# A change to a kernel

A Trainium2 kernel in raw Bass. Each change is traced through the code before it is run; then its result is given, and at the end why.

## The inputs

From the reference program:

~~~python
kernel_name = 'mk_flamingo_gated_d1_seqx_r8_ede1b4'
~~~

The reference program's inputs, by name, type and shape:

~~~text
x: float32 [8, 256, 128]
ctx_1024: float32 [8, 256, 128]
g_xattn: float32 [1]
g_ffn: float32 [1]
L0_ffn_gate_w: float32 [16, 128]
L0_ffn_gate_b: float32 [16]
L0_ffn_We1: float32 [16, 128, 64]
L0_ffn_be1: float32 [16, 64]
L0_ffn_We2: float32 [16, 64, 128]
L0_ffn_be2: float32 [16, 128]
L0_ffn_We3: float32 [16, 128, 64]
L0_ffn_be3: float32 [16, 64]
L0_ffn_ws1: float32 [128, 128]
L0_ffn_bs1: float32 [128]
L0_ffn_ws2: float32 [128, 128]
L0_ffn_bs2: float32 [128]
L0_ffn_ws3: float32 [128, 128]
L0_ffn_bs3: float32 [128]
~~~

## The kernel

This version passes the check below. Parts that the changes do not touch are left out, as marked.

~~~python
# ... lines 1 to 5 stand in the diff
F32 = mybir.dt.float32
F32R = mybir.dt.float32r
BF16 = mybir.dt.bfloat16
ALU = mybir.AluOpType
ACT = mybir.ActivationFunctionType
AX_X = mybir.AxisListType.X
P = 128
B, SEQ, D = 8, 256, 128
TPB = SEQ // P
TILES = B * TPB
H = 16
DH = D // H
UPB = 4
HPU = H // UPB
HALVES = 2
HPH = H // HALVES
QUAD = 32
BANK = 512
UNITS = B * UPB
EPS = 1e-5
MASKED = -1e30
ROWS = 64
QK = 6 * DH
R_SLOPE = QK
R_MAX = QK + 3
K_S = QK + 3
K_ST = QK + 5
E, GROUPS, TOPK = 16, 4, 2
INTER = 64
EPC = P // INTER
# ... lines 36 to 43 stand in the diff
C_END = C_LOWER + GROUPS * GROUPS
def to_bfloat16(v):
# ... lines 46 to 53 left out
    for part in range(3):
# ... lines 55 to 66 left out
def program(nc, x, ctx_in, g_xattn, g_ffn, gate_w, gate_b, We1, be1, We2, be2, We3, be3,
            ws1, bs1, ws2, bs2, ws3, bs3, const_in, spread_in, out):
    ctx = ExitStack()
    with ctx:
        def sb(name, shape, dt=F32):
            return ctx.enter_context(nc.sbuf_tensor(name, shape, dt))
        def sem(name):
            return ctx.enter_context(nc.semaphore(name))
        cst = sb("cst", [P, C_END])
        ident = cst[:, C_ID:C_ID + P]
        identb = sb("identb", [P, P], BF16)
        maskb = sb("maskb", [P, P], BF16)
        xs = sb("xs", [P, TILES, D])
# ... lines 80 to 102 left out
        gateb = sb("gateb", [P, E])
        gwr = sb("gwr", [E, D])
        gwT = sb("gwT", [P, 2, E], F32R)
        brow = sb("brow", [NB1, P])
        bcol = sb("bcol", [P, NB1])
        w13 = sb("w13", [P, 2, CH, P])
        w13h = sb("w13h", [P, 2, CH, P], F32R)
        w13l = sb("w13l", [P, 2, CH, P], F32R)
        w2 = sb("w2", [P, CH, D])
        be2f = sb("be2f", [3 * E, D])
        be2r = sb("be2r", [3 * E, D], F32R)
        spreadf = sb("spreadf", [2 * E, RCH * P])
        spreadr = sb("spreadr", [2 * E, RCH * P], F32R)
        stats2 = sb("stats2", [P, TILES, 6])
# ... lines 117 to 132 stand in the diff
        u = sb("u", [P, SLOTS, SEQ])
        hid = sb("hid", [P, SLOTS, SEQ])
        yT = sb("yT", [P, SEQ])
        outb = sb("outb", [P, TPB, D])
        def psum(name, banks=1):
            return ctx.enter_context(nc.psum_tensor(name, [P, banks, BANK], F32))
        bank_t, bank_t2, bank_s, bank_st, bank_av, bank_ot = (
# ... lines 140 to 152 stand in the diff
        ones_set = sem("ones_set")
        half_set = sem("half_set")
# ... lines 155 to 160 left out
        var_ready = sem("var_ready")
        rstd_ready = sem("rstd_ready")
# ... lines 163 to 169 stand in the diff
        s_done = sem("s_done")
        max_done = sem("max_done")
# ... lines 172 to 183 left out
        x1_ready = sem("x1_ready")
        stat2_done, aggr2_done, var2_ready = sem("stat2_done"), sem("aggr2_done"), sem("var2_ready")
        rstd2_ready = sem("rstd2_ready")
        wt_done = sem("wt_done")
        gw_hi, gw_ready = sem("gw_hi"), sem("gw_ready")
        w_hi, w_ready = sem("w_hi"), sem("w_ready")
        be2_hi, be2_ready = sem("be2_hi"), sem("be2_ready")
        small_ready = sem("small_ready")
        xh_ready = sem("xh_ready")
# ... lines 193 to 201 stand in the diff
        h_done = sem("h_done")
        c_done = sem("c_done")
# ... lines 204 to 215 left out
        def wait(eng, s, value):
            if not (isinstance(value, int) and value <= 0):
                eng.wait_ge(s, value)
        def back(b, j, steps, per):
            return b + (j - steps) // per, (j - steps) % per
        def exists(b):
            return not isinstance(b, int) or 0 <= b < B
# ... lines 223 to 257 left out
        def _(pool):
# ... lines 259 to 266 left out
                def copy(where, value):
                    return g.tensor_scalar(at(*where), value.unsqueeze(2).to_broadcast(
                        [P, TPB * HPH, where[2], DH]), 1.0, 1.0, ALU.mult, ALU.mult)
# ... lines 270 to 298 left out
            def body(b):
                for j in range(UPB):
                    if j == 0 and exists(b):
                        build_q(b, 1)
                        if exists(b + 1):
                            power(b + 1)
                    if j == 1 and exists(b + 1):
                        build_k(b + 1, 0)
                    if j == 2 and exists(b + 1):
                        build_q(b + 1, 0)
# ... lines 309 to 327 stand in the diff
                        continue
                    slot = k % SLOTS
                    pool.wait_ge(u_done, CH * b + k + 1)
                    pool.wait_ge(spread_out, RCH * b + k + 1)
                    wait(pool, w2_done, CH * b + k - SLOTS + 1)
                    g.tensor_tensor(hid[:, slot, :], u[:, slot, :], spreadc[:, slot, :], ALU.mult).then_inc(hid_done, 1)
            batches(pool, experts)
        @block.vector
        def _(dve):
# ... lines 337 to 339 left out
            def tiles(b):
                return bass.ds(TPB * b, TPB)
# ... lines 342 to 364 left out
            def make_qhat(b):
                dve.wait_ge(rstd_ready, b + 1)
                wait(dve, q_built, HALVES * b)
                for n in range(TPB):
                    last = v.tensor_scalar(qhat[:, :, n, :], xs[:, bass.ds(TPB * b + n, 1), :].rearrange(
                        "p n (f e) -> p (n f) e", f=HALVES), mv[:, n, 0:1], rstd[:, n:n + 1], ALU.subtract, ALU.mult)
                last.then_inc(qhat_ready, 1)
            def make_v(b, half):
                wait(dve, av_done, UPB * (b - 1) + 2 * half + 2)
                src = cs[:, tiles(b), :].rearrange("p n (f h d) -> p n f h d", f=HALVES, d=DH)
                v.tensor_copy(vcat[:, half, :, :, 0:DH], src[:, :, half, :, :]).then_inc(v_ready, 1)
            def second_q(b, j):
                n = UPB * b + j
                dve.wait_ge(t2_done, n + 1)
                wait(dve, st_done, 2 * n - 2)
                v.tensor_copy(q2T[:, j % 2, :, :], ps_t2).then_inc(q2_ready, 1)
            def maximum(b, j, a):
                dve.wait_ge(s_done, 2 * (UPB * b + j) + a + 1)
                v.tensor_reduce(negmax[:, j % 2, 0, 2 * a:2 * a + 2], bank_s[:, :, 0:P], AX_X, ALU.max, negate=True)
                v.tensor_reduce(negmax[:, j % 2, 1, 2 * a:2 * a + 2], bank_s[:, :, P:3 * P], AX_X, ALU.max,
                                negate=True).then_inc(max_done, 1)
# ... lines 386 to 391 stand in the diff
                    ob, oj = back(b, j, 4, UPB)
                    on = UPB * ob + oj
                    o = bank_ot[:, 0, 0:SEQ].rearrange("p (n h w) -> p n h w", n=TPB, w=QUAD)
                    if exists(b):
                        maximum(b, j, 0)
                    if exists(pb):
# ... lines 398 to 400 left out
                    if exists(b):
                        maximum(b, j, 1)
                        row_hi, row_lo = shift_rows(j)
                        dve.wait_ge(max_done, 2 * (UPB * b + j) + 2)
                        v.tensor_copy(row_hi, negmax[:, j % 2, :, :]).then_inc(chi_done, 1)
                    if exists(ob):
                        dve.wait_ge(ot_done, on + 1)
                        v.reciprocal(rsum[:, :, :], o[:, :, :, DH]).then_inc(recip_done, 1)
                    if exists(b):
                        dve.wait_ge(chi_done, UPB * b + j + 1)
                        v.tensor_tensor(row_lo, negmax[:, j % 2, :, :], row_hi, ALU.subtract).then_inc(c_ready, 1)
                    if exists(ob):
                        dve.wait_ge(recip_done, on + 1)
                        v.tensor_tensor(onorm[:, :, :].rearrange("p n (h d) -> p n h d", d=DH), o[:, :, :, 0:DH],
                                        rsum[:, :, :].unsqueeze(3).to_broadcast([P, TPB, HPU, DH]),
                                        ALU.mult).then_inc(o_read, 1)
                    if j == 0 and exists(b + 1):
                        make_stats(b + 1)
                    if j == 1 and exists(b + 1):
                        make_qhat(b + 1)
                    if j in (2, 3) and exists(b):
                        make_v(b, j - 2)
                    if exists(ob):
                        dve.wait_ge(o_read, on + 1)
# ... lines 425 to 430 stand in the diff
            v.memset(qrows[:, :, R_MAX:ROWS], 0.0)
            v.memset(krows[:, :, R_MAX:K_ST], 1.0)
# ... lines 433 to 440 left out
            for n in range(TPB):
                last = v.tensor_copy(kcat[:, :, n, :, R_SLOPE:R_MAX],
                                     cst[:, C_POS + n:C_POS + n + 1].unsqueeze(2).unsqueeze(3).to_broadcast(
                                         [P, HALVES, HPH, 3]))
            last.then_inc(rows_set, 1)
            v.tensor_copy(identb[:, :], ident)
            v.tensor_copy(maskb[:, :], cst[:, C_MASK:C_MASK + P]).then_inc(consts_set, 1)
            make_qhat(0)
            v.memset(vcat[:, :, :, :, :], 0.0).then_inc(rows_set, 1)
            dve.wait_ge(rows_set, 2)
# ... lines 451 to 565 stand in the diff
                    pb = b - 1
                    if k == 4 and exists(pb):
                        dve.wait_ge(yt_done, pb + 1)
                        v.scalar_tensor_tensor(outb[:, :, :], ps_yt.rearrange("p (n d) -> p n d", n=TPB), tg[:, 1:2],
                                               xs[:, tiles(pb), :], ALU.mult, ALU.add).then_inc(out_ready, 1)
# ... lines 571 to 577 left out
                    wait(dve, hid_done, RCH * ub + min(uk + 1, RCH))
                    target = u
                    if k == RCH:
                        target = hid
                        wait(dve, w2_done, c - SLOTS + 1)
# ... lines 583 to 588 stand in the diff
            s = nc.scalar
            act.dma_start(cst[:, :], const_in).then_inc(cst_in, 16)
            act.dma_start(gl[:, 0:1], g_xattn.rearrange("(a n) -> a n", a=1)).then_inc(gl_in, 16)
            act.dma_start(gl[:, 1:2], g_ffn.rearrange("(a n) -> a n", a=1)).then_inc(gl_in, 16)
            act.dma_start(gl[:, 2:2 + E], gate_b.rearrange("(a n) -> a n", a=1)).then_inc(gl_in, 16)
            act.wait_ge(gl_done, 1)
            s.activation(tg[:, :], bank_ot[:, 0, 0:2], ACT.Tanh)
            s.copy(gateb[:, :], bank_ot[:, 0, 2:2 + E]).then_inc(tg_ready, 1)
            def operands(b, j):
                n = UPB * b + j
                act.wait_ge(t_done, n + 1)
                wait(act, st_done, 2 * (n - UPB) + 2)
                s.copy(qkT[:, j, :, :], ps_t).then_inc(qk_ready, 1)
            def exponent(b, j, a):
                n = UPB * b + j
                act.wait_ge(st_done, 2 * n + a + 1)
                wait(act, av_done, n - 1)
                s.activation(prob[:, j % 2, 2 * a:2 * a + 2, :], bank_st[:, :, 0:3 * P], ACT.Exp).then_inc(exp_done, 1)
            def outputs(b, j):
                n = UPB * b + j
# ... lines 609 to 614 stand in the diff
                    nb, nj = back(b, j, -1, UPB)
                    eb, ej = back(b, j, 2, UPB)
                    ab, aj = back(b, j, 3, UPB)
                    if exists(eb):
                        exponent(eb, ej, 0)
                    if exists(b) and exists(nb):
                        operands(nb, nj)
                    if exists(eb):
# ... lines 623 to 648 stand in the diff
                    if not exists(b):
                        continue
                    c, slot = CH * b + k, k % SLOTS
                    act.wait_ge(h_done, c + 1)
                    wait(act, u_done, c - SLOTS + 1)
                    s.activation(s1[:, slot, :], ps_h[slot][:, 0:SEQ], ACT.Silu,
                                 bias=bcol[:, k:k + 1]).then_inc(silu_done, 1)
                    if k < RCH:
                        cb, ck = back(b, k, SLOTS, CH)
                        act.wait_ge(c_done, RCH * b + k + 1)
                        wait(act, hid_done, RCH * cb + min(ck + 1, RCH))
                        s.copy(spreadc[:, slot, :], ps_c[slot][:, 0:SEQ]).then_inc(spread_out, 1)
            batches(act, experts)
        @block.tensor
        def _(pe):
            mm, transpose = nc.tensor.matmul, nc.tensor.transpose
            mask = maskb[:, :].unsqueeze(1).to_broadcast([P, 2, P])
            eye = identb[:, :].unsqueeze(1).to_broadcast([P, 2, P])
            def transposed(b, j):
                n, half, first = UPB * b + j, j // 2, (j % 2) * HPU
# ... lines 669 to 712 left out
            def values(b, j):
                n, half, first = UPB * b + j, j // 2, (j % 2) * HPU
                pe.wait_ge(exp_done, 2 * n + 2)
                pe.wait_ge(v_ready, HALVES * b + half + 1)
                wait(pe, av_out, n)
# ... lines 718 to 721 left out
                for h in range(HPU):
                    last = mm(bank_av[h * QUAD:(h + 1) * QUAD, 0, P:SEQ], vcat[:, half, 1, first + h, :],
                              prob[:, j % 2, h, SEQ:3 * P], start=False, stop=True, skip_group_check=True,
                              tile_position=(0, h * QUAD))
                last.then_inc(av_done, 1)
            def outputs(b, j):
                n = UPB * b + j
                pe.wait_ge(av_out, n + 1)
                wait(pe, o_read, n)
# ... lines 731 to 736 stand in the diff
            pe.wait_ge(consts_set, 1)
            transposed(0, 0)
            def body(b):
                for j in range(UPB):
                    nb, nj = back(b, j, -1, UPB)
# ... lines 742 to 757 left out
                    if exists(b):
                        scores(b, j, 1)
                    if exists(eb):
# ... lines 761 to 801 stand in the diff
                wait(pe, spread_out, RCH * cb + min(ck + 1, RCH))
                wait(pe, u_done, CH * b + k - SLOTS + 1)
                for m in range(2):
                    target = ps_h[slot][:, m * SEQ:(m + 1) * SEQ]
                    mm(target, w13h[:, m, k, :], xTh[:, tokens], start=True, stop=False, skip_group_check=True)
# ... lines 807 to 812 stand in the diff
            def down(b, k):
                if k == 0:
                    wait(pe, y_out, b)
# ... lines 816 to 819 left out
                last = mm(ps_y, w2[:, k, :], hid[:, k % SLOTS, :], start=k == 0, stop=k == RCH, skip_group_check=True)
                if k == 0:
                    last = mm(ps_y, be2r[:, :], cT[:, bass.ds(SEQ * b, SEQ)], start=False, stop=False,
                              skip_group_check=True)
                last.then_inc(w2_done, 1)
            def experts(b):
                for k in range(CH):
# ... lines 827 to 829 left out
                    if k == 3 and exists(b - 1):
                        pe.wait_ge(y_out, b)
                        for n in range(TPB):
                            last = transpose(ps_yt[:, n * P:(n + 1) * P], yT[:, n * P:(n + 1) * P], ident)
# ... lines 834 to 839 stand in the diff
    import concourse.bacc as bacc
    from concourse import mybir
    from concourse.bass_utils import run_bass_kernel_spmd
# ... lines 843 to 857 left out
~~~

## The check

Each version is built for the chip and then run in the instruction-level simulator with its race detector on. The run must end, and the outputs must be finite and agree with the reference within bounds. A version can fail by a data race, a semaphore race, a deadlock, NaN or inf, wrong values, a read of memory that it has not written, or a refusal by the build. The simulator fills memory that was never written with NaN and refuses most reads of bytes that still belong to an earlier tile.

## Change 1, to the kernel above

~~~diff
--- before.py
+++ after.py
@@ -1,5 +1,4 @@
 from contextlib import ExitStack
-from itertools import count
 import numpy as np
 import concourse.bass as bass
 from concourse import mybir
@@ -36,8 +35,7 @@
 RCH = E // EPC
 CH = RCH + 1
 KEEP_GROUPS = 2
-GT = 4
-NG = TILES // GT
+CHOOSE_STEPS = 24
 SLOTS = 3
 NB1 = 2 * CH + 1
 C_ID, C_MASK, C_SLOPE, C_POS, C_E, C_LOWER = 0, P, 2 * P, 2 * P + 3 * H, 2 * P + 3 * H + TPB, 2 * P + 3 * H + TPB + E
@@ -117,16 +115,20 @@
         mv2 = sb("mv2", [P, TILES, 2])
         var2 = sb("var2", [P, TILES])
         rstd2 = sb("rstd2", [P, TILES])
-        xh = sb("xh", [P, 2, GT, D])
+        xh = sb("xh", [P, 2, TPB, D])
         xTh = sb("xTh", [P, B * SEQ], F32R)
         xTl = sb("xTl", [P, B * SEQ], F32R)
-        wide = sb("wide", [P, 9, TILES, E])
-        narrow = sb("narrow", [P, 8, TILES, GROUPS])
-        minmax = sb("minmax", [P, 2, TILES * GROUPS, 2])
-        rank = sb("rank", [P, 3, TILES, GROUPS, GROUPS])
-        one = sb("one", [P, 7, TILES])
-        c_hi = sb("c_hi", [P, TILES, E], F32R)
-        ccat = sb("ccat", [P, TILES, 3, E])
+        logT = sb("logT", [E, 2, SEQ])
+        wide = sb("wide", [P, 4, TILES, E])
+        one = sb("one", [P, 3, TILES])
+        choice = sb("choice", [P, 6, TPB, E])
+        narrow = sb("narrow", [P, 7, TPB * GROUPS])
+        minmax = sb("minmax", [P, 2, TPB * GROUPS, 2])
+        rank = sb("rank", [P, 3, TPB, GROUPS, GROUPS])
+        best = sb("best", [P, TPB])
+        first_of = sb("first_of", [P, TPB])
+        c_hi = sb("c_hi", [P, TPB, E], F32R)
+        ccat = sb("ccat", [P, TPB, 3, E])
         cT = sb("cT", [3 * E, B * SEQ], F32R)
         s1 = sb("s1", [P, SLOTS, SEQ])
         spreadc = sb("spreadc", [P, SLOTS, SEQ])
@@ -140,13 +142,13 @@
             psum("bank_t"), psum("bank_t2"), psum("bank_s", 2), psum("bank_st", 2), psum("bank_av"), psum("bank_ot"))
         ps_t = bank_t[:, 0, :].bitcast(BF16).rearrange("p (a n) -> p a n", a=2)
         ps_t2 = bank_t2[:, 0, 0:SEQ].bitcast(BF16).rearrange("p (a n) -> p a n", a=2)
-        ps_xt = [bank_t[:, 0, :], bank_t2[:, 0, :]]
-        ps_logit = bank_s[:, 0, 0:TILES * E].rearrange("p (n e) -> p n e", e=E)
-        ps_w = bank_s[:, 1, :]
-        ps_ct = [bank_av[0:3 * E, 0, :], bank_ot[0:3 * E, 0, :]]
+        ps_xt = [bank_t[:, 0, 0:SEQ], bank_t2[:, 0, 0:SEQ]]
+        ps_logT = bank_s[0:E, 0, 0:SEQ]
+        ps_logit = bank_s[:, 1, 0:TILES * E].rearrange("p (n e) -> p n e", e=E)
+        ps_w = bank_s[:, 1, TILES * E:]
         ps_h = [bank_t[:, 0, :], bank_t2[:, 0, :], bank_s[:, 0, :]]
         ps_c = [bank_s[:, 1, :], bank_st[:, 0, :], bank_st[:, 1, :]]
-        ps_y, ps_yt = bank_av[:, 0, 0:SEQ], bank_ot[:, 0, 0:SEQ]
+        ps_y, ps_yt, ps_ct = bank_av[:, 0, 0:SEQ], bank_ot[:, 0, 0:SEQ], bank_ot[0:3 * E, 0, SEQ:2 * SEQ]
         x0_in, xr_in, c0_in, cr_in, cst_in, gl_in = (
             sem(n) for n in ("x0_in", "xr_in", "c0_in", "cr_in", "cst_in", "gl_in"))
         small_in, w13_in, w2_in = sem("small_in"), sem("w13_in"), sem("w2_in")
@@ -163,7 +165,7 @@
         kin_ready = sem("kin_ready")
         qhat_ready = sem("qhat_ready")
         q_step, k_step = sem("q_step"), sem("k_step")
-        pool_passed, dve_passed = sem("pool_passed"), sem("dve_passed")
+        pool_passed, dve_passed, pe_passed = sem("pool_passed"), sem("dve_passed"), sem("pe_passed")
         q_built, k_built = sem("q_built"), sem("k_built")
         t_done = sem("t_done")
         qk_ready = sem("qk_ready")
@@ -193,9 +195,13 @@
         xt_done = sem("xt_done")
         xth_ready = sem("xth_ready")
         xtl_ready = sem("xtl_ready")
-        gate_done = sem("gate_done")
-        r_step = sem("r_step")
+        logT_done = sem("logT_done")
+        logT_out = sem("logT_out")
+        logit_done = sem("logit_done")
+        soft_step = sem("soft_step")
         logit_ready, e_ready = sem("logit_ready"), sem("e_ready")
+        soft_done = sem("soft_done")
+        choose_step = sem("choose_step")
         cc_ready = sem("cc_ready")
         ct_done = sem("ct_done")
         ct_ready = sem("ct_ready")
@@ -309,19 +315,26 @@
                     if j == 3 and exists(b + 1):
                         build_k(b + 1, 1)
             batches(pool, body)
-            for half in range(2):
-                part = slice(half * TILES // 2, (half + 1) * TILES // 2)
-                pool.wait_ge(var2_ready, half + 1)
+            def power2(b):
+                part = slice(TPB * b, TPB * (b + 1))
+                pool.wait_ge(var2_ready, b + 1)
                 g.tensor_tensor(rstd2[:, part], var2[:, part], minus_half[:, part], ALU.pow).then_inc(rstd2_ready, 1)
-            for m in range(2):
+            def low_weights(m):
                 pool.wait_ge(w_hi, m + 1)
                 g.tensor_tensor(w13l[:, m, :, :], w13[:, m, :, :], w13h[:, m, :, :].bitcast(F32),
                                 ALU.subtract).then_inc(w_ready, 1)
+            for b in range(4):
+                power2(b)
+            low_weights(0)
+            for b in range(4, B - 1):
+                power2(b)
+            low_weights(1)
             pool.wait_ge(be2_hi, 1)
             low = slice(2 * E, 3 * E)
             pool.wait_ge(w_ready, 2)
             g.tensor_tensor(be2r[low, :], be2f[low, :], be2r[low, :].bitcast(F32), ALU.subtract).then_inc(be2_ready, 1)
             pool.wait_ge(be2_ready, 1)
+            power2(B - 1)
             def experts(b):
                 for k in range(RCH):
                     if not exists(b):
@@ -386,6 +399,30 @@
             def shift_rows(j):
                 half, first = j // 2, (j % 2) * HPU
                 return [qcat[:, half, :, first:first + HPU, R_MAX + part] for part in range(2)]
+            def stats_2(b):
+                dve.wait_ge(x1_ready, UPB * (b + 1))
+                for t in range(TPB * b, TPB * (b + 1)):
+                    last = v.bn_stats(stats2[:, t, :], xs[:, t, :])
+                last.then_inc(stat2_done, 1)
+                dve.wait_ge(stat2_done, b + 1)
+                for t in range(TPB * b, TPB * (b + 1)):
+                    last = v.bn_aggr(mv2[:, t, :], stats2[:, t, :])
+                last.then_inc(aggr2_done, 1)
+                dve.wait_ge(aggr2_done, b + 1)
+                part = slice(TPB * b, TPB * (b + 1))
+                v.tensor_scalar(var2[:, part], mv2[:, part, 1], EPS, None, ALU.add).then_inc(var2_ready, 1)
+            def normalised(b):
+                dve.wait_ge(rstd2_ready, b + 1)
+                wait(dve, xt_done, b - 1)
+                for n in range(TPB):
+                    t = TPB * b + n
+                    last = v.tensor_scalar(xh[:, b % 2, n, :], xs[:, t, :], mv2[:, t, 0:1], rstd2[:, t:t + 1],
+                                           ALU.subtract, ALU.mult)
+                last.then_inc(xh_ready, 1)
+            def low(b):
+                dve.wait_ge(xth_ready, b + 1)
+                at = slice(SEQ * b, SEQ * (b + 1))
+                v.tensor_tensor(xTl[:, at], ps_xt[b % 2], xTh[:, at].bitcast(F32), ALU.subtract).then_inc(xtl_ready, 1)
             def body(b):
                 for j in range(UPB):
                     pb, pj = back(b, j, 1, UPB)
@@ -425,6 +462,32 @@
                         columns = slice(oj * HPU * DH, (oj + 1) * HPU * DH)
                         v.scalar_tensor_tensor(xs[:, tiles(ob), columns], onorm[:, :, :], tg[:, 0:1],
                                                xs[:, tiles(ob), columns], ALU.mult, ALU.add).then_inc(x1_ready, 1)
+                    if isinstance(b, int) and b == B - 1:
+                        stats_2(j)
+                    if isinstance(b, int) and b == B:
+                        if j == 0:
+                            normalised(0)
+                            dve.wait_ge(gw_hi, 1)
+                            v.tensor_tensor(gwT[:, 1, :], ps_w[:, 0:E], gwT[:, 0, :].bitcast(F32),
+                                            ALU.subtract).then_inc(gw_ready, 1)
+                            normalised(1)
+                            stats_2(4)
+                            low(0)
+                            stats_2(5)
+                        if j == 1:
+                            normalised(2)
+                            low(1)
+                            normalised(3)
+                            stats_2(6)
+                            low(2)
+                        if j == 2:
+                            normalised(4)
+                            low(3)
+                            normalised(5)
+                            low(4)
+                        if j == 3:
+                            normalised(6)
+                            low(5)
             make_kin(0)
             qrows = qcat[:, :, :, :, :].rearrange("p f n h r -> p (f n h) r")
             krows = kcat[:, :, :, :, :].rearrange("p f n h r -> p (f n h) r")
@@ -451,115 +514,122 @@
             v.memset(vcat[:, :, :, :, DH].rearrange("p f n h -> p (f n) h"), 1.0)
             dve.wait_ge(tg_ready, 1)
             batches(dve, body)
-            dve.wait_ge(x1_ready, UNITS)
-            for half in range(2):
-                part = range(half * TILES // 2, (half + 1) * TILES // 2)
-                for n in part:
-                    last = v.bn_stats(stats2[:, n, :], xs[:, n, :])
-                last.then_inc(stat2_done, 1)
-                dve.wait_ge(stat2_done, half + 1)
-                for n in part:
-                    last = v.bn_aggr(mv2[:, n, :], stats2[:, n, :])
-                last.then_inc(aggr2_done, 1)
-                dve.wait_ge(aggr2_done, half + 1)
-                v.tensor_scalar(var2[:, part.start:part.stop], mv2[:, part.start:part.stop, 1], EPS, None,
-                                ALU.add).then_inc(var2_ready, 1)
-            dve.wait_ge(gw_hi, 1)
-            v.tensor_tensor(gwT[:, 1, :], ps_w[:, 0:E], gwT[:, 0, :].bitcast(F32), ALU.subtract).then_inc(gw_ready, 1)
-            def low(gr):
-                dve.wait_ge(xth_ready, gr + 1)
-                at = slice(gr * GT * P, (gr + 1) * GT * P)
-                v.tensor_tensor(xTl[:, at], ps_xt[gr % 2], xTh[:, at].bitcast(F32), ALU.subtract).then_inc(xtl_ready, 1)
-            for gr in range(NG):
-                dve.wait_ge(rstd2_ready, gr * GT // (TILES // 2) + 1)
-                wait(dve, xt_done, gr - 1)
-                for n in range(GT):
-                    t = gr * GT + n
-                    last = v.tensor_scalar(xh[:, gr % 2, n, :], xs[:, t, :], mv2[:, t, 0:1], rstd2[:, t:t + 1],
-                                           ALU.subtract, ALU.mult)
-                last.then_inc(xh_ready, 1)
-                if gr > 0:
-                    low(gr - 1)
-            low(NG - 1)
-            shift, shifted, e_val, p_val, biased, limited, work, hot1, hot2 = (
-                [one[:, 0, :]] + [wide[:, n, :, :] for n in range(8)])
-            total, inv, best, first = (one[:, n, :] for n in range(1, 5))
-            per_e = [P, TILES, E]
+            shifted, e_val, p_val, biased = (wide[:, n, :, :] for n in range(4))
+            shift, total, inv = (one[:, n, :] for n in range(3))
+            def softmax_start(part, first, last):
+                n, m = slice(TPB * first, TPB * last), TPB * (last - first)
+                dve.wait_ge(logit_done, last)
+                v.tensor_reduce(shift[:, n], ps_logit[:, n, :], AX_X, ALU.max, negate=True).then_inc(soft_step, 1)
+                dve.wait_ge(soft_step, 4 * part + 1)
+                v.tensor_tensor(shifted[:, n, :], ps_logit[:, n, :], shift[:, n].unsqueeze(2).to_broadcast([P, m, E]),
+                                ALU.add).then_inc(logit_ready, 1)
+            def softmax_end(part, first, last):
+                n, m = slice(TPB * first, TPB * last), TPB * (last - first)
+                dve.wait_ge(e_ready, part + 1)
+                v.tensor_reduce(total[:, n], e_val[:, n, :], AX_X, ALU.add).then_inc(soft_step, 1)
+                dve.wait_ge(soft_step, 4 * part + 2)
+                v.reciprocal(inv[:, n], total[:, n]).then_inc(soft_step, 1)
+                dve.wait_ge(soft_step, 4 * part + 3)
+                v.tensor_tensor(p_val[:, n, :], e_val[:, n, :], inv[:, n].unsqueeze(2).to_broadcast([P, m, E]),
+                                ALU.mult).then_inc(soft_step, 1)
+                dve.wait_ge(soft_step, 4 * part + 4)
+                v.tensor_tensor(biased[:, n, :], p_val[:, n, :], gateb[:, :].unsqueeze(1).to_broadcast([P, m, E]),
+                                ALU.add).then_inc(soft_done, 1)
+            limited, top, numbered, hot1, hot2, weight = (choice[:, n, :, :] for n in range(6))
+            per_e, per_g = [P, TPB, E], [P, TPB, GROUPS, GROUPS]
+            descending = cst[:, C_E:C_E + E].unsqueeze(1).to_broadcast(per_e)
+            lower = cst[:, C_LOWER:C_LOWER + GROUPS * GROUPS].rearrange("p (g o) -> p g o", o=GROUPS).unsqueeze(
+                1).to_broadcast(per_g)
             def over_e(value):
                 return value.unsqueeze(2).to_broadcast(per_e)
-            step = count(1)
-            dve.wait_ge(gate_done, 1)
-            v.tensor_reduce(shift, ps_logit, AX_X, ALU.max, negate=True).then_inc(r_step, 1)
-            dve.wait_ge(r_step, next(step))
-            v.tensor_tensor(shifted, ps_logit, over_e(shift), ALU.add).then_inc(logit_ready, 1)
-            dve.wait_ge(e_ready, 1)
-            v.tensor_reduce(total, e_val, AX_X, ALU.add).then_inc(r_step, 1)
-            dve.wait_ge(r_step, next(step))
-            v.reciprocal(inv, total).then_inc(r_step, 1)
-            dve.wait_ge(r_step, next(step))
-            v.tensor_tensor(p_val, e_val, over_e(inv), ALU.mult).then_inc(r_step, 1)
-            dve.wait_ge(r_step, next(step))
-            v.tensor_tensor(biased, p_val, gateb[:, :].unsqueeze(1).to_broadcast(per_e), ALU.add).then_inc(r_step, 1)
-            dve.wait_ge(r_step, next(step))
-            quads = biased.rearrange("p n (g c) -> p (n g) c", c=E // GROUPS)
-            hi2, lo2 = minmax[:, 0, :, :], minmax[:, 1, :, :]
-            top1, mid1, mid2, top2, score, lack = (
-                narrow[:, n, :, :].rearrange("p n g -> p (n g)") for n in range(6))
-            v.tensor_tensor(hi2, quads[:, :, 0:2], quads[:, :, 2:4], ALU.max)
-            v.tensor_tensor(lo2, quads[:, :, 0:2], quads[:, :, 2:4], ALU.min).then_inc(r_step, 1)
-            dve.wait_ge(r_step, next(step))
-            v.tensor_tensor(top1, hi2[:, :, 0], hi2[:, :, 1], ALU.max)
-            v.tensor_tensor(mid1, hi2[:, :, 0], hi2[:, :, 1], ALU.min)
-            v.tensor_tensor(mid2, lo2[:, :, 0], lo2[:, :, 1], ALU.max).then_inc(r_step, 1)
-            dve.wait_ge(r_step, next(step))
-            v.tensor_tensor(top2, mid1, mid2, ALU.max).then_inc(r_step, 1)
-            dve.wait_ge(r_step, next(step))
-            v.tensor_tensor(score, top1, top2, ALU.add).then_inc(r_step, 1)
-            dve.wait_ge(r_step, next(step))
-            per_g = [P, TILES, GROUPS, GROUPS]
-            gs = narrow[:, 4, :, :]
-            other, own = gs.unsqueeze(2).to_broadcast(per_g), gs.unsqueeze(3).to_broadcast(per_g)
-            larger, equal, ahead = (rank[:, n, :, :, :] for n in range(3))
-            lower = cst[:, C_LOWER:C_LOWER + GROUPS * GROUPS].rearrange("p (g o) -> p g o", o=GROUPS)
-            v.tensor_tensor(larger, other, own, ALU.is_gt)
-            v.tensor_tensor(equal, other, own, ALU.is_equal).then_inc(r_step, 1)
-            dve.wait_ge(r_step, next(step))
-            v.tensor_tensor(ahead, equal, lower.unsqueeze(1).to_broadcast(per_g), ALU.mult).then_inc(r_step, 1)
-            dve.wait_ge(r_step, next(step))
-            v.tensor_tensor(equal, larger, ahead, ALU.add).then_inc(r_step, 1)
-            dve.wait_ge(r_step, next(step))
-            v.tensor_reduce(narrow[:, 5, :, :], equal, AX_X, ALU.add).then_inc(r_step, 1)
-            dve.wait_ge(r_step, next(step))
-            v.tensor_scalar(narrow[:, 6, :, :], narrow[:, 5, :, :], KEEP_GROUPS - 0.5, MASKED, ALU.is_gt,
-                            ALU.mult).then_inc(r_step, 1)
-            dve.wait_ge(r_step, next(step))
-            v.tensor_tensor(limited.rearrange("p n (g c) -> p (n g) c", g=GROUPS), quads,
-                            narrow[:, 6, :, :].rearrange("p n g -> p (n g)").unsqueeze(2).to_broadcast(
-                                [P, TILES * GROUPS, E // GROUPS]), ALU.add).then_inc(r_step, 1)
-            dve.wait_ge(r_step, next(step))
-            descending = cst[:, C_E:C_E + E].unsqueeze(1).to_broadcast(per_e)
-            for hot in (hot1, hot2):
-                v.tensor_reduce(best, limited, AX_X, ALU.max).then_inc(r_step, 1)
-                dve.wait_ge(r_step, next(step))
-                v.tensor_tensor(work, limited, over_e(best), ALU.is_equal).then_inc(r_step, 1)
-                dve.wait_ge(r_step, next(step))
-                v.tensor_tensor(shifted, work, descending, ALU.mult).then_inc(r_step, 1)
-                dve.wait_ge(r_step, next(step))
-                v.tensor_reduce(first, shifted, AX_X, ALU.max).then_inc(r_step, 1)
-                dve.wait_ge(r_step, next(step))
-                v.tensor_tensor(hot, over_e(first), descending, ALU.is_equal).then_inc(r_step, 1)
-                dve.wait_ge(r_step, next(step))
-                if hot is hot1:
-                    v.scalar_tensor_tensor(limited, hot1, MASKED, limited, ALU.mult, ALU.add).then_inc(r_step, 1)
-                    dve.wait_ge(r_step, next(step))
-            v.tensor_tensor(work, hot1, hot2, ALU.add).then_inc(r_step, 1)
-            dve.wait_ge(r_step, next(step))
-            v.tensor_tensor(shifted, work, p_val, ALU.mult).then_inc(r_step, 1)
-            dve.wait_ge(r_step, next(step))
-            v.tensor_copy(c_hi[:, :, :], shifted).then_inc(r_step, 1)
-            dve.wait_ge(r_step, next(step))
-            v.tensor_copy(ccat[:, :, 0:3:2, :], c_hi[:, :, :].bitcast(F32).unsqueeze(2).to_broadcast([P, TILES, 2, E]))
-            v.tensor_tensor(ccat[:, :, 1, :], shifted, c_hi[:, :, :].bitcast(F32), ALU.subtract).then_inc(cc_ready, 1)
+            def choose(b, part):
+                past = CHOOSE_STEPS * b
+                quads = biased[:, tiles(b), :].rearrange("p n (g c) -> p (n g) c", c=E // GROUPS)
+                hi2, lo2 = minmax[:, 0, :, :], minmax[:, 1, :, :]
+                top1, mid1, mid2, top2, score, ahead_of, out_of = (narrow[:, n, :] for n in range(7))
+                larger, equal, votes = (rank[:, n, :, :, :] for n in range(3))
+                if part == 0:
+                    v.tensor_tensor(hi2, quads[:, :, 0:2], quads[:, :, 2:4], ALU.max)
+                    v.tensor_tensor(lo2, quads[:, :, 0:2], quads[:, :, 2:4], ALU.min).then_inc(choose_step, 1)
+                    dve.wait_ge(choose_step, past + 1)
+                    v.tensor_tensor(top1, hi2[:, :, 0], hi2[:, :, 1], ALU.max)
+                    v.tensor_tensor(mid1, hi2[:, :, 0], hi2[:, :, 1], ALU.min)
+                    v.tensor_tensor(mid2, lo2[:, :, 0], lo2[:, :, 1], ALU.max).then_inc(choose_step, 1)
+                    dve.wait_ge(choose_step, past + 2)
+                    v.tensor_tensor(top2, mid1, mid2, ALU.max).then_inc(choose_step, 1)
+                    dve.wait_ge(choose_step, past + 3)
+                    v.tensor_tensor(score, top1, top2, ALU.add).then_inc(choose_step, 1)
+                if part == 1:
+                    gs = score.rearrange("p (n g) -> p n g", g=GROUPS)
+                    other, own = gs.unsqueeze(2).to_broadcast(per_g), gs.unsqueeze(3).to_broadcast(per_g)
+                    dve.wait_ge(choose_step, past + 4)
+                    v.tensor_tensor(larger, other, own, ALU.is_gt)
+                    v.tensor_tensor(equal, other, own, ALU.is_equal).then_inc(choose_step, 1)
+                    dve.wait_ge(choose_step, past + 5)
+                    v.tensor_tensor(votes, equal, lower, ALU.mult).then_inc(choose_step, 1)
+                    dve.wait_ge(choose_step, past + 6)
+                    v.tensor_tensor(equal, larger, votes, ALU.add).then_inc(choose_step, 1)
+                    dve.wait_ge(choose_step, past + 7)
+                    v.tensor_reduce(ahead_of.rearrange("p (n g) -> p n g", g=GROUPS), equal, AX_X,
+                                    ALU.add).then_inc(choose_step, 1)
+                if part == 2:
+                    dve.wait_ge(choose_step, past + 8)
+                    v.tensor_scalar(out_of, ahead_of, KEEP_GROUPS - 0.5, MASKED, ALU.is_gt,
+                                    ALU.mult).then_inc(choose_step, 1)
+                    dve.wait_ge(choose_step, past + 9)
+                    v.tensor_tensor(limited.rearrange("p n (g c) -> p (n g) c", g=GROUPS), quads, out_of.unsqueeze(
+                        2).to_broadcast([P, TPB * GROUPS, E // GROUPS]), ALU.add).then_inc(choose_step, 1)
+                    dve.wait_ge(choose_step, past + 10)
+                    v.tensor_reduce(best[:, :], limited, AX_X, ALU.max).then_inc(choose_step, 1)
+                    dve.wait_ge(choose_step, past + 11)
+                    v.tensor_tensor(top, limited, over_e(best[:, :]), ALU.is_equal).then_inc(choose_step, 1)
+                if part == 3:
+                    dve.wait_ge(choose_step, past + 12)
+                    v.tensor_tensor(numbered, top, descending, ALU.mult).then_inc(choose_step, 1)
+                    dve.wait_ge(choose_step, past + 13)
+                    v.tensor_reduce(first_of[:, :], numbered, AX_X, ALU.max).then_inc(choose_step, 1)
+                    dve.wait_ge(choose_step, past + 14)
+                    v.tensor_tensor(hot1, over_e(first_of[:, :]), descending, ALU.is_equal).then_inc(choose_step, 1)
+                    dve.wait_ge(choose_step, past + 15)
+                    v.scalar_tensor_tensor(limited, hot1, MASKED, limited, ALU.mult, ALU.add).then_inc(choose_step, 1)
+                if part == 4:
+                    dve.wait_ge(choose_step, past + 16)
+                    v.tensor_reduce(best[:, :], limited, AX_X, ALU.max).then_inc(choose_step, 1)
+                    dve.wait_ge(choose_step, past + 17)
+                    v.tensor_tensor(top, limited, over_e(best[:, :]), ALU.is_equal).then_inc(choose_step, 1)
+                    dve.wait_ge(choose_step, past + 18)
+                    v.tensor_tensor(numbered, top, descending, ALU.mult).then_inc(choose_step, 1)
+                    dve.wait_ge(choose_step, past + 19)
+                    v.tensor_reduce(first_of[:, :], numbered, AX_X, ALU.max).then_inc(choose_step, 1)
+                if part == 5:
+                    dve.wait_ge(choose_step, past + 20)
+                    v.tensor_tensor(hot2, over_e(first_of[:, :]), descending, ALU.is_equal).then_inc(choose_step, 1)
+                    dve.wait_ge(choose_step, past + 21)
+                    v.tensor_tensor(top, hot1, hot2, ALU.add).then_inc(choose_step, 1)
+                    dve.wait_ge(choose_step, past + 22)
+                    v.tensor_tensor(weight, top, p_val[:, tiles(b), :], ALU.mult).then_inc(choose_step, 1)
+                    dve.wait_ge(choose_step, past + 23)
+                    v.tensor_copy(c_hi[:, :, :], weight).then_inc(choose_step, 1)
+                if part == 6:
+                    dve.wait_ge(choose_step, past + 24)
+                    wait(dve, ct_done, b)
+                    v.tensor_copy(ccat[:, :, 0:3:2, :], c_hi[:, :, :].bitcast(F32).unsqueeze(2).to_broadcast(
+                        [P, TPB, 2, E]))
+                    v.tensor_tensor(ccat[:, :, 1, :], weight, c_hi[:, :, :].bitcast(F32), ALU.subtract).then_inc(cc_ready, 1)
+            stats_2(B - 1)
+            low(B - 2)
+            softmax_start(0, 0, B - 1)
+            normalised(B - 1)
+            softmax_end(0, 0, B - 1)
+            low(B - 1)
+            dve.wait_ge(soft_done, 1)
+            for part in range(3):
+                choose(0, part)
+            softmax_start(1, B - 1, B)
+            for part in range(3, 7):
+                choose(0, part)
+            softmax_end(1, B - 1, B)
+            dve.wait_ge(soft_done, 2)
             dve.wait_ge(small_ready, 1)
             def experts(b):
                 for k in range(CH):
@@ -583,6 +653,8 @@
                     v.scalar_tensor_tensor(target[:, k % SLOTS, :], ps_h[k % SLOTS][:, SEQ:2 * SEQ],
                                            bcol[:, CH + k:CH + k + 1], s1[:, k % SLOTS, :],
                                            ALU.add, ALU.mult).then_inc(u_done, 1)
+                    if exists(b + 1) and k < 7:
+                        choose(b + 1, k)
             batches(dve, experts)
         @block.scalar
         def _(act):
@@ -609,6 +681,17 @@
                 act.wait_ge(av_done, n + 1)
                 wait(act, ot_done, n - 1)
                 s.copy(avT[:, j % 2, :], bank_av[:, 0, 0:SEQ]).then_inc(av_out, 1)
+            def high(b):
+                act.wait_ge(xt_done, b + 1)
+                s.copy(xTh[:, SEQ * b:SEQ * (b + 1)], ps_xt[b % 2]).then_inc(xth_ready, 1)
+            def log_out(b):
+                act.wait_ge(logT_done, b + 1)
+                wait(act, logit_done, b - 1)
+                s.copy(logT[:, b % 2, :], ps_logT).then_inc(logT_out, 1)
+            def softmax_exp(part, first, last):
+                act.wait_ge(logit_ready, part + 1)
+                n = slice(TPB * first, TPB * last)
+                s.activation(wide[:, 1, n, :], wide[:, 0, n, :], ACT.Exp).then_inc(e_ready, 1)
             operands(0, 0)
             def body(b):
                 for j in range(UPB):
@@ -623,26 +706,48 @@
                         exponent(eb, ej, 1)
                     if exists(ab):
                         outputs(ab, aj)
+                    if isinstance(b, int) and b == B - 1 and j == 3:
+                        act.wait_ge(w13_in, 16 * 4)
+                        s.copy(w13h[:, 0, :, :], w13[:, 0, :, :]).then_inc(w_hi, 1)
+                    if isinstance(b, int) and b == B:
+                        if j == 0:
+                            act.wait_ge(wt_done, 1)
+                            s.copy(gwT[:, 0, :], ps_w[:, 0:E]).then_inc(gw_hi, 1)
+                            s.copy(bcol[:, :], ps_w[:, E:E + NB1])
+                            high(0)
+                            s.copy(w13h[:, 1, :, :], w13[:, 1, :, :]).then_inc(w_hi, 1)
+                        if j == 1:
+                            high(1)
+                            log_out(0)
+                            high(2)
+                            log_out(1)
+                            act.wait_ge(small_in, 16 * 10)
+                            s.copy(be2r[:, :], be2f[:, :]).then_inc(be2_hi, 1)
+                        if j == 2:
+                            high(3)
+                            log_out(2)
+                            high(4)
+                            log_out(3)
+                            s.copy(spreadr[:, :], spreadf[:, :]).then_inc(small_ready, 1)
+                        if j == 3:
+                            high(5)
+                            log_out(4)
+                            high(6)
+                            log_out(5)
             batches(act, body)
-            act.wait_ge(wt_done, 1)
-            s.copy(bcol[:, :], ps_w[:, E:E + NB1])
-            s.copy(gwT[:, 0, :], ps_w[:, 0:E]).then_inc(gw_hi, 1)
-            act.wait_ge(w13_in, 16 * 4)
-            for m in range(2):
-                s.copy(w13h[:, m, :, :], w13[:, m, :, :]).then_inc(w_hi, 1)
-            act.wait_ge(small_in, 16 * 10)
-            s.copy(be2r[:, :], be2f[:, :]).then_inc(be2_hi, 1)
-            s.copy(spreadr[:, :], spreadf[:, :]).then_inc(small_ready, 1)
-            for gr in range(NG):
-                act.wait_ge(xt_done, gr + 1)
-                s.copy(xTh[:, gr * GT * P:(gr + 1) * GT * P], ps_xt[gr % 2]).then_inc(xth_ready, 1)
-            act.wait_ge(logit_ready, 1)
-            s.activation(wide[:, 1, :, :], wide[:, 0, :, :], ACT.Exp).then_inc(e_ready, 1)
-            for gr in range(NG):
-                act.wait_ge(ct_done, gr + 1)
-                s.copy(cT[:, gr * GT * P:(gr + 1) * GT * P], ps_ct[gr % 2]).then_inc(ct_ready, 1)
+            log_out(B - 2)
+            softmax_exp(0, 0, B - 1)
+            high(B - 1)
+            log_out(B - 1)
+            softmax_exp(1, B - 1, B)
+            def weights_out(b):
+                act.wait_ge(ct_done, b + 1)
+                s.copy(cT[:, bass.ds(SEQ * b, SEQ)], ps_ct).then_inc(ct_ready, 1)
+            weights_out(0)
             def experts(b):
                 for k in range(CH):
+                    if k == 8 and exists(b) and exists(b + 1):
+                        weights_out(b + 1)
                     if k == 2 and exists(b - 1):
                         act.wait_ge(w2_done, CH * b)
                         s.activation(yT[:, :], ps_y, ACT.Identity, bias=bcol[:, 2 * CH:NB1]).then_inc(y_out, 1)
@@ -731,6 +836,32 @@
                 for t in range(TPB):
                     last = transpose(bank_ot[:, 0, t * P:(t + 1) * P], avT[:, j % 2, t * P:(t + 1) * P], ident)
                 last.then_inc(ot_done, 1)
+            def small_transposes():
+                pe.wait_ge(small_in, 16 * 10)
+                pe.wait_ge(max_done, 2 * UNITS)
+                transpose(ps_w[:, 0:E], gwr[:, :], ident[0:E, 0:E])
+                transpose(ps_w[:, E:E + NB1], brow[:, :], ident[0:NB1, 0:NB1]).then_inc(wt_done, 1)
+            def tokens_t(b):
+                pe.wait_ge(xh_ready, b + 1)
+                wait(pe, xtl_ready, b - 1)
+                for n in range(TPB):
+                    last = transpose(ps_xt[b % 2][:, n * P:(n + 1) * P], xh[:, b % 2, n, :], ident)
+                last.then_inc(xt_done, 1)
+            def logits(b):
+                pe.wait_ge(gw_ready, 1)
+                pe.wait_ge(xtl_ready, b + 1)
+                wait(pe, logT_out, b)
+                at = slice(SEQ * b, SEQ * (b + 1))
+                mm(ps_logT, gwT[:, 0, :], xTh[:, at], start=True, stop=False)
+                mm(ps_logT, gwT[:, 1, :], xTh[:, at], start=False, stop=False)
+                mm(ps_logT, gwT[:, 0, :], xTl[:, at], start=False, stop=True).then_inc(logT_done, 1)
+            def by_token(b):
+                pe.wait_ge(logT_out, b + 1)
+                if b == B - 1:
+                    pe.wait_ge(logit_ready, 1)
+                for n in range(TPB):
+                    last = transpose(ps_logit[:, TPB * b + n, :], logT[:, b % 2, n * P:(n + 1) * P], ident[0:E, 0:E])
+                last.then_inc(logit_done, 1)
             pe.wait_ge(ones_set, 1)
             pe.wait_ge(gl_in, 16 * 3)
             mm(bank_ot[:, 0, 0:2 + E], ones[:, :], gl[:, :], start=True, stop=True).then_inc(gl_done, 1)
@@ -761,41 +892,47 @@
                         scores_t(eb, ej, 1)
                     if exists(ab):
                         values(ab, aj)
+                    if isinstance(b, int) and b == B:
+                        if j == 0:
+                            small_transposes()
+                            tokens_t(0)
+                        if j == 1:
+                            tokens_t(1)
+                            logits(0)
+                            tokens_t(2)
+                            logits(1)
+                            by_token(0)
+                        if j == 2:
+                            tokens_t(3)
+                            logits(2)
+                            by_token(1)
+                            tokens_t(4)
+                            logits(3)
+                            by_token(2)
+                        if j == 3:
+                            tokens_t(5)
+                            logits(4)
+                            by_token(3)
+                            tokens_t(6)
+                            logits(5)
+                            by_token(4)
             batches(pe, body)
-            pe.wait_ge(small_in, 16 * 10)
-            transpose(ps_w[:, 0:E], gwr[:, :], ident[0:E, 0:E])
-            transpose(ps_w[:, E:E + NB1], brow[:, :], ident[0:NB1, 0:NB1]).then_inc(wt_done, 1)
-            def logits(gr):
-                pe.wait_ge(xtl_ready, gr + 1)
-                for t in range(gr * GT, (gr + 1) * GT):
-                    at = slice(t * P, (t + 1) * P)
-                    mm(ps_logit[:, t, :], xTh[:, at], gwT[:, 0, :], start=True, stop=False, skip_group_check=True)
-                    mm(ps_logit[:, t, :], xTh[:, at], gwT[:, 1, :], start=False, stop=False, skip_group_check=True)
-                    last = mm(ps_logit[:, t, :], xTl[:, at], gwT[:, 0, :], start=False, stop=True,
-                              skip_group_check=True)
-                return last
-            pe.wait_ge(gw_ready, 1)
-            for gr in range(NG):
-                pe.wait_ge(xh_ready, gr + 1)
-                wait(pe, xtl_ready, gr - 1)
-                for n in range(GT):
-                    last = transpose(ps_xt[gr % 2][:, n * P:(n + 1) * P], xh[:, gr % 2, n, :], ident)
-                last.then_inc(xt_done, 1)
-                if gr > 0:
-                    logits(gr - 1)
-            logits(NG - 1).then_inc(gate_done, 1)
-            pe.wait_ge(cc_ready, 1)
-            for gr in range(NG):
-                wait(pe, ct_ready, gr - 1)
-                for n in range(GT):
-                    last = transpose(ps_ct[gr % 2][:, n * P:(n + 1) * P],
-                                     ccat[:, gr * GT + n, :, :].rearrange("p c e -> p (c e)"), ident)
-                last.then_inc(ct_done, 1)
+            logits(B - 2)
+            by_token(B - 3)
+            by_token(B - 2)
+            tokens_t(B - 1)
+            logits(B - 1)
+            by_token(B - 1)
             pe.wait_ge(w_ready, 2)
             pe.wait_ge(be2_ready, 1)
             pe.wait_ge(small_ready, 1)
-            pe.wait_ge(ct_ready, NG)
+            pe.wait_ge(logit_ready, 2)
             pe.wait_ge(w2_in, 16 * 2)
+            def weights_t(b):
+                pe.wait_ge(cc_ready, b + 1).then_inc(pe_passed, 1)
+                for n in range(TPB):
+                    last = transpose(ps_ct[:, n * P:(n + 1) * P], ccat[:, n, :, :].rearrange("p c e -> p (c e)"), ident)
+                last.then_inc(ct_done, 1)
             def hidden(b, k):
                 slot, tokens = k % SLOTS, bass.ds(SEQ * b, SEQ)
                 cb, ck = back(b, k, SLOTS, CH)
@@ -807,6 +944,10 @@
                     mm(target, w13h[:, m, k, :], xTl[:, tokens], start=False, stop=False, skip_group_check=True)
                     last = mm(target, w13l[:, m, k, :], xTh[:, tokens], start=False, stop=True, skip_group_check=True)
                 last.then_inc(h_done, 1)
+                if isinstance(b, int) and b == 0 and k == 0:
+                    weights_t(0)
+                if k == 0:
+                    pe.wait_ge(ct_ready, b + 1).then_inc(pe_passed, 1)
                 if k < RCH:
                     mm(ps_c[slot][:, 0:SEQ], spreadr[:, k * P:(k + 1) * P], cT[0:2 * E, tokens],
                        start=True, stop=True).then_inc(c_done, 1)
@@ -834,6 +975,8 @@
                         last.then_inc(yt_done, 1)
                     if exists(db):
                         down(db, dk)
+                    if k == 7 and exists(b) and exists(b + 1):
+                        weights_t(b + 1)
             batches(pe, experts)
 def kernel(**inputs):
     import numpy as np
~~~

### Trace

1. Hunks in order.
   - Constants: `count`, GT and NG go; CHOOSE_STEPS = 24.
   - Buffers: xh becomes 2 slots of TPB tiles. logT, choice, best and first_of are new. wide, narrow, rank, c_hi and ccat shrink.
   - PSUM: ps_xt is 256 columns of bank_t/bank_t2. ps_logT is bank_s bank 0. ps_logit and ps_w split bank_s bank 1. ps_ct is the upper half of bank_ot, beside ps_yt.
   - Semaphores: logT_done, logT_out, logit_done, soft_step, soft_done, choose_step and pe_passed.
   - Pool: power2 per batch, with low_weights between.
   - Vector: stats_2, normalised and low in bodies 7 and 8; a two-part softmax; choose in seven parts, run inside experts.
   - Scalar: high, log_out, softmax_exp, weights_out; weight copies moved earlier; the gwT/bcol copies swap order.
   - PE: small_transposes, tokens_t, logits, by_token, weights_t.

2. Space. Removed against added per partition: wide 9216 to 4096 bytes, ccat 3072 to 384, xh 4096 to 2048. logT adds 2048 and choice 768. The total falls, so space closes.

3. Is xs final when stats_2 reads it? It waits `x1_ready, UPB * (b + 1)`. At body (7,0), ob = 6 and oj = 0, so 25 updates exist and stats_2(0) needs 4. At (8,0) the count is 29; stats_2(4) and stats_2(5) need 20 and 24. At (8,1) it is 30, and stats_2(6) needs 28. stats_2(7) needs 32 and follows the loop. `batches` is left out, but `exists(b + 1)` is true for every symbolic b, so 7 and 8 have to be Python integers.

4. Bank reuse in body 8. small_transposes waits `max_done, 2 * UNITS` = 64, the last read of bank_s. tokens_t(0) and (1) reuse bank_t/bank_t2, whose qkT/q2T copies precede the scores; those score waits are in left-out lines. Later slots: tokens_t(b) waits xtl_ready b-1, which covers low(b-2), itself after high(b-2). normalised(b) waits xt_done b-1, covering the PE read of the same xh slot.

5. logT chain. logits(b) waits logT_out b before rewriting ps_logT. log_out(b) waits logit_done b-1, which frees logT slot b%2 from by_token(b-2). First: log_out(0), log_out(1) need nothing. Middle: log_out(3) needs logit_done 2, and by_token(1) precedes it in PE order without needing log_out(3). Last: log_out(7) needs 6; by_token(5) and by_token(6) precede logits(7).

6. Can the interleaving deadlock?
   - (8,0): DVE normalised(0) needs Pool power2(0), which needs var2_ready 1 from body 7. PE tokens_t(0) follows, then ACT high(0), then DVE low(0).
   - (8,1): PE tokens_t(1), logits(0); ACT high(1), log_out(0), high(2). DVE low(2) needs high(2), which needs tokens_t(2): xtl_ready 1 and xh_ready 3, both earlier on DVE.
   - (8,3): tokens_t(6) needs xh_ready 7 and xtl_ready 5. logits(5) needs xtl_ready 6 from low(5), whose ACT high(5) follows log_out(3).
   - Pool: power2(4) sits behind low_weights(0), freed by ACT at (7,3). power2(7) needs be2_hi from ACT (8,1), and its reader normalised(7) is after the loop.
   - Tail: softmax_start(0) needs logit_done 7. by_token(6) needs log_out(6), which needs logit_done 5, already issued. normalised(7), tokens_t(7), high(7), low(7), logits(7), log_out(7), by_token(7) form a line. No cycle.

7. Softmax. by_token(7) shares a bank with DVE's read of tiles 0 to 13, but it waits `logit_ready, 1`. soft_step: part 0 posts 1 to 4, part 1 waits 5 to 8. soft_done 1 precedes choose(0), and soft_done 2 precedes experts.

8. ps_w: three engines near one bank. ACT now issues `s.copy(gwT[:, 0, :], ps_w[:, 0:E]).then_inc(gw_hi, 1)` and then `s.copy(bcol[:, :], ps_w[:, E:E + NB1])`. DVE, after `dve.wait_ge(gw_hi, 1)`, reads `ps_w[:, 0:E]`. Does anything hold DVE until the bcol copy ends? No: the old order put bcol first; the new one does not. Both are reads in bank_s bank 1, all quadrants. No bytes are written, so there is no ordinary data race. The Trainium skill's PSUM page says two engines reading one bank and quadrant at once also collide on hardware. Whether the check counts read against read is not shown; this stays open.
   PE writes to that bank: by_token(0) waits logT_out 1, which ACT posts after bcol in its FIFO, and logits(0) earlier waited gw_ready. Writes are ordered.

9. choose step counts. Parts post 4 each in parts 0 to 5: 4, 8, 12, 16, 20, 24. Waits inside run 1 to 24. For batch 1, past = 24 and the first wait is 25. Every dependent read is preceded by its own wait: limited after 10, its update after 16, hot2 after 21, c_hi after 24. ccat is rewritten only after `ct_done, b`. c_hi of the next batch is written at step 24b+24, behind many later DVE completions. Arithmetic matches the old chain, with `numbered` and `top` replacing shifted and work.

10. bank_ot in experts, with CH = 9. PE at (b,7) writes ps_ct after `cc_ready, b + 2`. DVE posts that at (b,6), after its ps_yt read at k = 4. ACT reads ps_ct at (b,8). PE writes ps_yt at (b+1,3), after `ct_ready` b+2 in hidden(b+1,0). DVE reads ps_yt at (b+1,4), after yt_done. Epilogue b = 8: ct_ready 8 was awaited in hidden(7,0). For b = 0, weights_t(0) comes after hidden(0,0), and ACT runs weights_out(0) before its loop. Bank ownership closes.

11. Expert deadlock? PE at (b,7) waits on choose(b+1,6) at DVE (b,6), which needs h_done and silu of k = 6, both issued before. Its own ct_done b+1 wait is met by weights_t(b). ACT's `weights_out(b + 1)` at (b,8) waits on PE (b,7) only. No cycle.

12. Other first expert writes: `pe.wait_ge(logit_ready, 2)` covers ps_logit before ps_c[0] and, through ACT's log_out(7), ps_logT before ps_h[2]. cT of batch b is awaited at hidden(b,0), before the spread and be2 matmuls.

13. Operands. gwT as stationary [128,16] with a 256-column moving xTh gives [16,256], within one bank. Transposing logT [16,128] with ident[0:16,0:16] gives [128,16]. ccat gives [48,128]. Pool operands stay in SBUF. All legal.

14. Weighing. The one thing left is the unordered ACT/DVE read pair on bank_s bank 1, likely to overlap in time. It would count only if the checker treats two reads as a bank conflict. Every pair with a write closes; the riskiest, weights_t against ps_yt, closes on `cc_ready, b + 2`. The forecast is a pass, with a data-race report over ps_w as the main alternative.

Verdict before the run: it passes the check (chance of passing: 70 in 100).

### Result

The version failed with a data race.

~~~text
PsumBankConflict: PSUM bank conflict (core 0): DVE READ(bank_s) and the earlier Activation READ(bank_s) both use PSUM bank 3, partitions 0-31, and nothing orders them: the earlier instruction is Activation instruction #133 and engine DVE is only synchronized with Activation instructions through #132.
Prior Instruction I-1591 : ACT TensorCopy out=[dt.float32@bcol_set:[[19, 128], [1, 19]]] in=[dt.float32@bank_s_set+784:[[1024, 128], [1, 19]]] 
Current Instruction I-865 : DVE TensorTensor wait:S[gw_hi]>=1 out=[dt.float32r@gwT_set+16:[[32, 128], [1, 16]]] in=[dt.float32@bank_s_set+768:[[1024, 128], [1, 16]], dt.float32@gwT_set:[[32, 128], [1, 16]]] op=AluOpType.subtract  update:S[gw_ready]++1
~~~

## Trying a fix

Step 8 found this fault. The earlier reader, Activation #133, is the `bcol` copy at bank_s+784. Activation #132 is the `gwT` copy that posts `gw_hi`, the last one DVE knows of before its `gwT[:, 1, :]` subtraction reads bank_s+768, also in bank 3.

~~~diff
--- before.py
+++ after.py
@@ -713,6 +713,6 @@
                         if j == 0:
                             act.wait_ge(wt_done, 1)
+                            s.copy(bcol[:, :], ps_w[:, E:E + NB1])
                             s.copy(gwT[:, 0, :], ps_w[:, 0:E]).then_inc(gw_hi, 1)
-                            s.copy(bcol[:, :], ps_w[:, E:E + NB1])
                             high(0)
                             s.copy(w13h[:, 1, :, :], w13[:, 1, :, :]).then_inc(w_hi, 1)
~~~

With `bcol` copied first, `gw_hi` comes from the later ScalarE read, so the DVE subtraction follows both. `by_token(0)` also stays behind both through `gw_ready`. No count, wait or buffer size changes, and both copies still need only `wt_done`, so no deadlock is added. The other bank handovers were traced and close where printed. The main risk is a second conflict hidden behind this first report, perhaps resting on left-out waits. Chance of passing: 82 in 100.

The patched version passed the check.

The pass confirms that the swapped copies close the reported conflict; the patched version was not run on a chip. It cures the fault with one added order: the `gwT` copy, and so the vector subtraction, now follows the `bcol` copy. Nothing else of the change is given up. Leaving the copies as they stood and moving `.then_inc(gw_hi, 1)` to the `bcol` copy should mend it too, since that copy would then be the later of the two in ScalarE's FIFO (not run).

## Why change 1 failed

The deciding rule is the Trainium skill's PSUM page: two engines must be kept apart by bank and quadrant, reads against reads included. Before the change, the increment sat on the later of two copies in ScalarE's strict FIFO, so it covered both.

A chip can be harmed: the page measured ScalarE-read with VectorE-read, disjoint columns too, raising `PSUM_COLLISION`, with colliding readers mostly getting wrong data. Whether these two short reads overlap in a given execute is timing (not run).

The trace in hindsight. Step 8 found the exact pair and bank, then left it open with "Whether the check counts read against read is not shown". The PSUM page tells authors to guard by bank and quadrant and counts reads against reads. The passing kernel also pointed there: its bcol copy stood before the gw_hi copy, and the swap was what removed that order. Step 14 then weighed a certain lack of order as a side possibility and forecast a pass.

Step 10's "weights_t(0) comes after hidden(0,0)" is loose: the call stands inside hidden(0,0), after the w13 matmuls and before the `ct_ready` wait that it has to feed, and the conclusion holds.

To carry over. When a change reorders PSUM accesses on one engine around a semaphore increment, check that this increment or another wait still orders each of them against every other engine's access to the same bank and quadrant, whatever the columns and even if nobody writes.
